# Filler matmuls on the tensor engine at three waits between the distance phase and the decayed aggregation

A Trainium2 kernel in raw Bass, reviewed for correctness before it was run.

## The reference

~~~python
import numpy as np
import jax
import jax.numpy as jnp
def _softmax(x, axis=-1):
    return jax.nn.softmax(x, axis=axis)
def _gelu(x):
    return jax.nn.gelu(x, approximate=True)
def _silu(x):
    return jax.nn.silu(x)
def _sigmoid(x):
    return jax.nn.sigmoid(x)
def _layernorm(x, axis=-1, eps=1e-05):
    m = jnp.mean(x, axis=axis, keepdims=True)
    v = jnp.var(x, axis=axis, keepdims=True)
    return (x - m) / jnp.sqrt(v + eps)
def _scatter_add(tgt, idx, src, axis=0):
    return tgt.at[idx].add(src)
def _segment_sum(src, seg, n):
    return jax.ops.segment_sum(src, seg, n)
kernel_name = 'mk_adj_preln_d4_adj_r2_6950bc'
def setup_inputs(seed: int=0):
    np.random.seed(seed)
    _w = jnp.asarray
    def _rec_inputs():
        import jax
        import jax.numpy as jnp
        _gk = jax.random.key(seed)
        x = -0.000929 + 1 * jax.random.normal(jax.random.fold_in(_gk, 1), (3327, 64), jnp.float32)
        _a = jax.random.bernoulli(jax.random.fold_in(_gk, 2), 0.00480914, (3327, 3327))
        _a = jnp.logical_or(_a, jnp.swapaxes(_a, -1, -2))
        _a = jnp.logical_or(_a, jnp.eye(3327, dtype=bool))
        _af = _a.astype(jnp.float32)
        adj = _af
        return (x, adj)
    x, adj = _rec_inputs()
    def _L0_gnn_setup():
        import jax, jax.numpy as jnp
        import numpy as np
        N, D_IN, D_OUT = (8192, 64, 64)
        AVG_DEG = 32.0
        L2_EPS = 1e-12
        key = jax.random.key(seed)
        kx, ka, kw, kb = jax.random.split(key, 4)
        X = jax.random.normal(kx, (N, D_IN), dtype=jnp.float32)
        adj = (jax.random.uniform(ka, (N, N)) < AVG_DEG / N).astype(jnp.float32)
        bound = 1.0 / np.sqrt(2 * D_IN)
        W = jax.random.uniform(kw, (2 * D_IN, D_OUT), dtype=jnp.float32, minval=-bound, maxval=bound)
        b = jax.random.uniform(kb, (D_OUT,), dtype=jnp.float32, minval=-bound, maxval=bound)
        return {'X': X, 'adj': adj, 'W': W, 'b': b}
    _L0_gnn_all = _L0_gnn_setup()
    _L0_gnn_in = {k: v for k, v in _L0_gnn_all.items() if k in ('W', 'b')}
    del _L0_gnn_all
    def _L1_gnn_setup():
        import jax, jax.numpy as jnp
        import numpy as np
        N, D, H = (8192, 64, 128)
        GAIN = 0.2
        key = jax.random.key(seed)
        ks = jax.random.split(key, 6)
        X = jax.random.normal(ks[0], (N, D), dtype=jnp.float32)
        t = jax.random.uniform(ks[1], (1,), dtype=jnp.float32)
        Wt = jax.random.uniform(ks[2], (N, N), dtype=jnp.float32)
        B = GAIN * jnp.eye(D, dtype=jnp.float32) + 0.01 * jax.random.normal(ks[3], (D, D), dtype=jnp.float32)
        W1 = jax.random.normal(ks[4], (D + 1, H), dtype=jnp.float32) * (1.0 / np.sqrt(D + 1))
        b1 = jnp.zeros((H,), dtype=jnp.float32)
        W2 = jax.random.normal(ks[5], (H, D), dtype=jnp.float32) * (1.0 / np.sqrt(H))
        b2 = jnp.zeros((D,), dtype=jnp.float32)
        return {'X': X, 't': t, 'Wt': Wt, 'B': B, 'W1': W1, 'b1': b1, 'W2': W2, 'b2': b2}
    _L1_gnn_all = _L1_gnn_setup()
    _L1_gnn_in = {k: v for k, v in _L1_gnn_all.items() if k in ('t', 'B', 'W1', 'b1', 'W2', 'b2')}
    del _L1_gnn_all
    def _L2_gnn_setup():
        import jax, jax.numpy as jnp
        import numpy as np
        CURV = 1.0
        MIN_NORM = 1e-15
        TANH_CLIP = 1.0 - 1e-05
        def _mobius_add(x, y, c):
            x2 = jnp.sum(x * x, axis=-1, keepdims=True)
            y2 = jnp.sum(y * y, axis=-1, keepdims=True)
            xy = jnp.sum(x * y, axis=-1, keepdims=True)
            num = (1.0 + 2.0 * c * xy + c * y2) * x + (1.0 - c * x2) * y
            den = 1.0 + 2.0 * c * xy + c ** 2 * x2 * y2
            return num / jnp.maximum(den, MIN_NORM)
        def _logmap(x, y, c):
            sub = _mobius_add(-x, y, c)
            sub_norm = jnp.maximum(jnp.linalg.norm(sub, axis=-1, keepdims=True), MIN_NORM)
            x2 = jnp.sum(x * x, axis=-1, keepdims=True)
            lam_x = 2.0 / jnp.maximum(1.0 - c * x2, MIN_NORM)
            sqrt_c = jnp.sqrt(c)
            arg = jnp.clip(sqrt_c * sub_norm, 0.0, TANH_CLIP)
            return 2.0 / (sqrt_c * lam_x) * jnp.arctanh(arg) * sub / sub_norm
        def _expmap(x, v, c):
            v_norm = jnp.maximum(jnp.linalg.norm(v, axis=-1, keepdims=True), MIN_NORM)
            x2 = jnp.sum(x * x, axis=-1, keepdims=True)
            lam_x = 2.0 / jnp.maximum(1.0 - c * x2, MIN_NORM)
            sqrt_c = jnp.sqrt(c)
            second = jnp.tanh(sqrt_c * lam_x * v_norm / 2.0) * v / (sqrt_c * v_norm)
            return _mobius_add(x, second, c)
        key = jax.random.key(seed)
        k1, k2, k3 = jax.random.split(key, 3)
        N, C_IN, C_OUT = (768, 64, 64)
        x = jax.random.normal(k1, (N, C_IN), dtype=jnp.float32) * 0.03
        adj = (jax.random.uniform(k2, (N, N)) < 0.02).astype(jnp.float32)
        bound = 1.0 / np.sqrt(C_IN)
        weight = jax.random.uniform(k3, (C_IN, C_OUT), dtype=jnp.float32, minval=-bound, maxval=bound)
        bias = jnp.zeros((C_OUT,), dtype=jnp.float32)
        return {'x': x, 'adj': adj, 'weight': weight, 'bias': bias}
    _L2_gnn_all = _L2_gnn_setup()
    _L2_gnn_in = {k: v for k, v in _L2_gnn_all.items() if k in ('weight', 'bias')}
    del _L2_gnn_all
    def _L3_gnn_setup():
        import jax, jax.numpy as jnp
        import numpy as np
        N, D_IN, D_OUT = (4096, 64, 64)
        MAX_NEIGH = 100
        DECAY = 0.5
        key = jax.random.key(seed)
        k1, k2, k3, k4 = jax.random.split(key, 4)
        stdv = 1.0 / np.sqrt(D_OUT)
        inputs = {'input': jax.random.normal(k1, (N, D_IN), dtype=jnp.float32), 'adj': jax.random.randint(k2, (N, N), 0, 2).astype(jnp.float32), 'weight': jax.random.uniform(k3, (D_IN, D_OUT), minval=-stdv, maxval=stdv, dtype=jnp.float32), 'bias': jax.random.uniform(k4, (D_OUT,), minval=-stdv, maxval=stdv, dtype=jnp.float32)}
        return inputs
    _L3_gnn_all = _L3_gnn_setup()
    _L3_gnn_in = {k: v for k, v in _L3_gnn_all.items() if k in ('weight', 'bias')}
    del _L3_gnn_all
    return {'x': x, 'adj': adj, 'L0_gnn_W': _L0_gnn_in['W'], 'L0_gnn_b': _L0_gnn_in['b'], 'L1_gnn_t': _L1_gnn_in['t'], 'L1_gnn_B': _L1_gnn_in['B'], 'L1_gnn_W1': _L1_gnn_in['W1'], 'L1_gnn_b1': _L1_gnn_in['b1'], 'L1_gnn_W2': _L1_gnn_in['W2'], 'L1_gnn_b2': _L1_gnn_in['b2'], 'L2_gnn_weight': _L2_gnn_in['weight'], 'L2_gnn_bias': _L2_gnn_in['bias'], 'L3_gnn_weight': _L3_gnn_in['weight'], 'L3_gnn_bias': _L3_gnn_in['bias']}
def reference(x, adj, L0_gnn_W, L0_gnn_b, L1_gnn_t, L1_gnn_B, L1_gnn_W1, L1_gnn_b1, L1_gnn_W2, L1_gnn_b2, L2_gnn_weight, L2_gnn_bias, L3_gnn_weight, L3_gnn_bias):
    import jax
    import jax.numpy as jnp
    def _L0_gnn_ref(X, adj, W, b):
        import jax, jax.numpy as jnp
        import numpy as np
        N, D_IN, D_OUT = (8192, 64, 64)
        AVG_DEG = 32.0
        L2_EPS = 1e-12
        deg = jnp.clip(jnp.sum(adj, axis=1, keepdims=True) + 1.0, 1.0, None)
        h_neigh = (adj @ X + X) / deg
        concat = jnp.concatenate([X, h_neigh], axis=1)
        z = concat @ W + b
        out = jax.nn.relu(z)
        norm = jnp.linalg.norm(out, axis=1, keepdims=True)
        return out / jnp.maximum(norm, L2_EPS)
    def _L1_gnn_ref(X, t, Wt, B, W1, b1, W2, b2):
        import jax, jax.numpy as jnp
        import numpy as np
        N, D, H = (8192, 64, 128)
        GAIN = 0.2
        n = X.shape[0]
        tcol = jnp.broadcast_to(t.reshape(1, 1), (n, 1))
        h = jnp.tanh(jnp.concatenate([X, tcol], axis=1) @ W1 + b1)
        u_intra = h @ W2 + b2
        XB = X @ B.T
        u_comm = Wt @ XB - jnp.sum(Wt, axis=1, keepdims=True) * XB
        return u_intra + u_comm
    def _L2_gnn_ref(x, adj, weight, bias):
        import jax, jax.numpy as jnp
        import numpy as np
        CURV = 1.0
        MIN_NORM = 1e-15
        TANH_CLIP = 1.0 - 1e-05
        def _mobius_add(x, y, c):
            x2 = jnp.sum(x * x, axis=-1, keepdims=True)
            y2 = jnp.sum(y * y, axis=-1, keepdims=True)
            xy = jnp.sum(x * y, axis=-1, keepdims=True)
            num = (1.0 + 2.0 * c * xy + c * y2) * x + (1.0 - c * x2) * y
            den = 1.0 + 2.0 * c * xy + c ** 2 * x2 * y2
            return num / jnp.maximum(den, MIN_NORM)
        def _logmap(x, y, c):
            sub = _mobius_add(-x, y, c)
            sub_norm = jnp.maximum(jnp.linalg.norm(sub, axis=-1, keepdims=True), MIN_NORM)
            x2 = jnp.sum(x * x, axis=-1, keepdims=True)
            lam_x = 2.0 / jnp.maximum(1.0 - c * x2, MIN_NORM)
            sqrt_c = jnp.sqrt(c)
            arg = jnp.clip(sqrt_c * sub_norm, 0.0, TANH_CLIP)
            return 2.0 / (sqrt_c * lam_x) * jnp.arctanh(arg) * sub / sub_norm
        def _expmap(x, v, c):
            v_norm = jnp.maximum(jnp.linalg.norm(v, axis=-1, keepdims=True), MIN_NORM)
            x2 = jnp.sum(x * x, axis=-1, keepdims=True)
            lam_x = 2.0 / jnp.maximum(1.0 - c * x2, MIN_NORM)
            sqrt_c = jnp.sqrt(c)
            second = jnp.tanh(sqrt_c * lam_x * v_norm / 2.0) * v / (sqrt_c * v_norm)
            return _mobius_add(x, second, c)
        c = CURV
        deg = jnp.maximum(adj.sum(axis=1, keepdims=True), 1e-08)
        w = adj / deg
        log_ij = _logmap(x[:, None, :], x[None, :, :], c)
        agg = jnp.einsum('ij,ijc->ic', w, log_ij)
        transformed = agg @ weight + bias
        origin = jnp.zeros_like(transformed)
        return _expmap(origin, transformed, c)
    def _L3_gnn_ref(input, adj, weight, bias):
        import jax, jax.numpy as jnp
        import numpy as np
        N, D_IN, D_OUT = (4096, 64, 64)
        MAX_NEIGH = 100
        DECAY = 0.5
        support = input @ weight
        mask = (adj != 0).astype(support.dtype)
        rank = jnp.cumsum(mask, axis=1)
        deg = rank[:, -1:]
        k = jnp.minimum(deg, float(MAX_NEIGH))
        pos = rank - (deg - k)
        w = mask * jnp.where(pos > 0, DECAY ** (k - pos), 0.0)
        out = w @ support + bias
        return out
    h = jnp.maximum(_layernorm(x, axis=-1), 0.0)
    x = x + _L0_gnn_ref(h, adj, L0_gnn_W, L0_gnn_b)
    h = jnp.maximum(_layernorm(x, axis=-1), 0.0)
    x = x + _L1_gnn_ref(h, L1_gnn_t, adj, L1_gnn_B, L1_gnn_W1, L1_gnn_b1, L1_gnn_W2, L1_gnn_b2)
    h = jnp.maximum(_layernorm(x, axis=-1), 0.0)
    x = x + _L2_gnn_ref(h, adj, L2_gnn_weight, L2_gnn_bias)
    h = jnp.maximum(_layernorm(x, axis=-1), 0.0)
    x = x + _L3_gnn_ref(h, adj, L3_gnn_weight, L3_gnn_bias)
    return x
_drawn_inputs = setup_inputs
def setup_inputs(seed=0):
    import zlib
    import numpy as np
    out = dict(_drawn_inputs(seed))
    spreads = {'L1_gnn_b1': (0.0, 0.315), 'L1_gnn_b2': (0.0, 0.1), 'L2_gnn_bias': (0.0, 0.329)}
    factors = {}
    for name, (base, spread) in spreads.items():
        noise = np.random.default_rng([zlib.crc32(name.encode()), seed]).standard_normal(out[name].shape)
        drawn = base * np.exp(spread * noise) if base else spread * noise
        out[name] = jnp.asarray(drawn.astype(out[name].dtype))
    for name, factor in factors.items():
        out[name] = (out[name] * factor).astype(out[name].dtype)
    return out
~~~

## The kernel before

This version passed the check below.

Parts that the change does not touch are left out, as marked.

~~~python
import concourse.bass as bass
from concourse import mybir
from contextlib import ExitStack
N = 3327
D = 64
HID = 128
P = 128
NB = 26
NP = NB * P
NC = NB // 2
CW = 2 * P
TURNS = 7
KN = 6
NW = D + 1
SPL = 3 * D
EXB = 38
UB = (8, 6)
UO = (0, 8)
UT = (2, 8)
HORIZON = 100
EDGE = 16384.0
MIN_NORM = 1e-15
LN_FLOOR = 2.0 ** -63
TANH_CLIP = 1.0 - 168 * 2.0 ** -24
EPS = 1e-05
L2_EPS = 1e-12
NORM_FLOOR = 2.0 ** -22
def gnn_stack(nc, x, adj_cols, adj_mask, w_self, w_neigh, b0, t1, bt1, w11, b11, w12, b12,
              w_hyp, b_hyp, w_dec, b_dec, out):
    fp32, bf16, i16 = mybir.dt.float32, mybir.dt.bfloat16, mybir.dt.int16
    ALU, ACT = mybir.AluOpType, mybir.ActivationFunctionType
    AX = mybir.AxisListType.X
    ctx = ExitStack()
    with ctx:
# ... lines 35 to 42 left out
        def sem(name):
            return ctx.enter_context(nc.semaphore(name))
# ... lines 45 to 84 left out
        zero_row = place("zero_row", [1, 512], bf16)
        ident16 = place("ident16", [P, P], bf16)
        order = place("order", [P, P], bf16)
        row_quad = place("row_quad", [P, 2, 4, D])
# ... lines 89 to 97 left out
        UW = [n * P for n in UB]
# ... lines 99 to 113 left out
        behind3 = cursor[0]
        adj4 = [place("adj4_0", [P, NB * CW], bf16)]
        assert cursor[0] <= nc.sbuf_usable_end, cursor
        cursor[0] = late
        adj4.append(place("adj4_1", [P, NB * CW], bf16))
        w_exp = [place(f"w_exp{k}", [P, NB, CW], i16) for k in range(2)]
        o_buf = place("o_buf", [P, 2, 2, D])
# ... lines 121 to 125 left out
        lo = ctx.enter_context(nc.psum_tensor("lo", [P, 2048], fp32))
        hi = ctx.enter_context(nc.psum_tensor("hi", [P, 2048], fp32))
        agg = lo[:, :].rearrange("p (b n) -> p b n", b=4)
        tp = hi[:, 0:512]
        mm = hi[:, 512:1024]
        ux = hi[:, 1024:1536].rearrange("p (b n) -> p b n", b=2)
        one = hi[:, 1536:2048]
        ux_bank = hi[:, 1024:1536]
        side_ps = [b.rearrange("p (b k n) -> p b k n", b=2, k=2) for b in (tp, mm)]
        dist_ps = hi[:, 0:1024]
        turn_ps = hi[:, 1024:2048].rearrange("p (k n) -> p k n", k=2)
# ... lines 137 to 183 left out
        dist_ready = sem("dist_ready")
        apart = sem("apart")
        prod_ready = sem("prod_ready")
        inv_ready = sem("inv_ready")
# ... lines 188 to 207 left out
        tanh3_ready = sem("tanh3_ready")
        adj4_loaded = [sem(f"adj4_loaded{k}") for k in range(2)]
        exps_made = [sem(f"exps_made{k}") for k in range(2)]
        exps_read = [sem(f"exps_read{k}") for k in range(2)]
# ... lines 212 to 233 left out
        UNITS = 4 * NC
        QUADS = [(j, min(4, NB - j)) for j in range(0, NB, 4)]
        NQ = len(QUADS)
        NORMS_AT = NC - NQ
        GROUP = [(j, min(4, NB - j)) for j in range(0, NB, 4)]
        GROUPS = ((len(GROUP) + 1) // 2, len(GROUP) // 2)
        W_SHIFT = 128.0 * HORIZON - EDGE
# ... lines 241 to 287 left out
        def _(pool):
# ... lines 289 to 322 left out
            pool.wait_ge(agg_ready, NC)
            step(pool.memset(ident16[:, :], 0.0))
            pool.affine_select(out=ident16[:, :], in_=ident16[:, :], compare_op=ALU.not_equal, fill=1.0,
                               base=0, pattern=[[-1, P]], channel_multiplier=1).then_inc(late_made, 1)
            step(pool.memset(order[:, :], 0.0))
# ... lines 328 to 380 left out
            def load_adj4(c, q):
                pool.dma_start(adj4[q][:, :], adj_cols[c]).then_inc(adj4_loaded[q], 16)
            load_adj4(0, 0)
            units(0)
            with pool.Fori(1, NC) as s:
                units(s)
            norm(UNITS - 1, 3)
            twice_atanh(UNITS - 2, 2)
            masked(NC - 1, 1)
            twice_atanh(UNITS - 1, 3)
            pool.wait_ge(tr_used, UNITS)
            load_adj4(1, 1)
            step(pool.memset(later[:, :, :], 0.0))
# ... lines 394 to 408 left out
        def _(act):
# ... lines 410 to 419 left out
            def copy_hT(c):
                act.wait_ge(turned, NQ + c + 1)
                act.activation(hT[0:D, :], tp[0:D, 0:CW], ACT.Copy).then_inc(hT_ready, 1)
            for i, (j, n) in enumerate(QUADS):
                act.wait_ge(turned, i + 1)
                if i >= 2:
                    act.wait_ge(z_ready, i - 1)
                act.activation(hT4[0:D, i % 2, 0:n * P], (tp, ux_bank)[i % 2][0:D, 0:n * P], ACT.Copy) \
                    .then_inc(hT_ready, 1)
            for k in range(NC + 1):
# ... lines 430 to 444 left out
            AHEAD = NC - 4
# ... lines 446 to 504 left out
            with act.Fori(1, NC) as s:
                units(s)
            step.turn(act3, UNITS, 2)
            step.n = 0
            logs(UNITS - 1, 3)
            def copy_feat(i):
                w = QUADS[i % NQ][1] * P
                act.wait_ge(quad_turned, i + 1)
                if i >= 2:
                    act.wait_ge(lin_ready, i - 1)
                act.activation(featT[:, i % 2, 0:w], (tp, ux_bank)[i % 2][0:D, 0:w], ACT.Copy) \
                    .then_inc(feat_ready, 1)
            for k, (j, n) in enumerate(QUADS):
                act.wait_ge(counts_turned, k + 1)
                act.activation(countsT[:, j * P:(j + n) * P], agg[0:NB, k % 2, 0:n * P], ACT.Copy) \
                    .then_inc(counts_copied, 1)
            for i in range(NQ):
                copy_feat(i)
            root(3 * NC + 1, pn[:, 6, :], pn[:, 5, :])
            act.wait_ge(nv_ready, 1)
            act.activation(pn[:, 7, :], pn[:, 6, :], ACT.Tanh).then_inc(tanh3_ready, 1)
            def group_weights(c, q, g):
                (j, n), k = GROUP[g], g % 2
                act.wait_ge(exps_made[k], GROUPS[k] * c + g // 2 + 1)
                if g == 0 and (not isinstance(c, int) or c >= 2):
                    act.wait_ge(agg_ready, 2 * NC + c - 1)
                act.activation(w_exp[q][:, j:j + n, :].rearrange("p j n -> p (j n)"),
                               exp_ps[k][:, 0:n * CW], ACT.Relu, bias=W_SHIFT).then_inc(exps_read[k], 1)
            for g in range(len(GROUP)):
                group_weights(0, 0, g)
            deviation(3 * NC + 2, pn[:, 2, :], pn[:, 3, :])
            for i in range(NQ, 2 * NQ):
                copy_feat(i)
            def weights(c, q):
                for g in range(0, len(GROUP), 2):
                    group_weights(c, q, g)
            weights(1, 1)
            with act.Fori(2, NC - 1, 2) as c:
                weights(c, 0)
                weights(c + 1, 1)
            weights(NC - 1, 0)
        @block.tensor
        def _(pe):
            pe.wait_ge(weights_loaded, 160)
            pe.wait_ge(consts_made, 2)
            pe.wait_ge(rows_made, 5)
            pe.matmul(one[:, 0:1], t_rows, t_one[:, :], start=True, stop=True).then_inc(bias_ps_ready, 1)
            def turn_pair(c):
                pe.wait_ge(h_ready, NQ + c + 1)
                pe.wait_ge(hT_ready, NQ + c)
                for b in range(2):
                    ins = pe.matmul(tp[0:D, b * P:(b + 1) * P], t_c[:, b, :], ident[:, :], start=True, stop=True)
                ins.then_inc(turned, 1)
            def turn_first(i):
                pe.wait_ge(h_ready, i + 1)
                if i >= 2:
                    pe.wait_ge(hT_ready, i - 1)
                for m in range(QUADS[i][1]):
                    ins = pe.transpose((tp, ux_bank)[i % 2][0:D, m * P:(m + 1) * P], h_quad[:, i % 2, m, :],
                                       ident[:, :])
                ins.then_inc(turned, 1)
            pe.wait_ge(bias_ready, 1)
            turn_first(0)
            for i in range(NQ):
                if i + 1 < NQ:
                    turn_first(i + 1)
                pe.wait_ge(hT_ready, i + 1)
                if i >= 2:
                    pe.wait_ge(z_split, i - 1)
                for m in range(QUADS[i][1]):
                    ins = pe.matmul((mm, one)[i % 2][:, m * P:(m + 1) * P], hT4[:, i % 2, m * P:(m + 1) * P],
                                    w0[:, :], start=True, stop=True)
                ins.then_inc(z_ready, 1)
            def gather(c, b, n, terms, width, first=0, last=NB):
                if b == 0 and first == 0 and n >= 2:
                    pe.wait_ge(agg_read, n - 1)
                for j in range(first, last):
                    ins = pe.matmul(agg[:, n % 2 * 2 + b, 0:width],
                                    adj[:, c, j * CW + b * P:j * CW + (b + 1) * P],
                                    terms[:, j, 0:width], start=(j == 0), stop=(j == NB - 1))
                if b == 1 and last == NB:
                    ins.then_inc(agg_ready, 1)
            EARLY = NC - 3
            pe.wait_ge(z_split, NQ)
            for k in range(NC + 2):
                c = k - 2
                if c >= 0:
                    turn_pair(c)
                if k < NC:
                    pe.wait_ge(adj_loaded[k % 2], (k // 2 + 1) * 16)
                    gather(k, 0, k, z_spl, SPL + NB)
                else:
                    pe.wait_ge(base_ready, EARLY)
                    gather(k - NC, 0, k, xb_spl, SPL, 0, 2 * EARLY)
                if c >= 0:
                    pe.wait_ge(hT_ready, NQ + c + 1)
                    if c >= 1:
                        pe.wait_ge(ux_copied, c)
                        pe.wait_ge(tanh_ready, c)
                    pe.matmul(mm[:, 0:CW], w1h[:, :], hT[0:D, :], start=True, stop=True).then_inc(hid_ready, 1)
                    for b in range(2):
                        pe.matmul(ux[:, b, 0:2 * D], hT[:, b * P:(b + 1) * P], w1u[:, :], start=b == 0, stop=False,
                                  skip_group_check=True)
                if k < NC:
                    gather(k, 1, k, z_spl, SPL + NB)
                else:
                    gather(k - NC, 1, k, xb_spl, SPL, 0, 2 * EARLY)
                if c >= 0:
                    pe.wait_ge(tanh_ready, c + 1)
                    for b in range(2):
                        ins = pe.matmul(ux[:, b, D:2 * D], hidT[:, b * P:(b + 1) * P], w1o[:, :],
                                        start=False, stop=b == 1, skip_group_check=True)
                    ins.then_inc(ux_ready, 1)
            pe.wait_ge(base_ready, NC)
            for c in range(NC):
                for b in range(2):
                    gather(c, b, NC + c, xb_spl, SPL, 2 * EARLY if c < 2 else 0)
            pe.wait_ge(late_made, 3)
            pe.wait_ge(agg_read, 2 * NC)
            def distances(s, r, u):
                t = 4 * s + 2 * r + u
                if t >= 1:
                    pe.wait_ge(apart, t)
                i = 2 * s + r
                for k, (w, v) in enumerate(((own[:, i, 0, :], far12), (own[:, i, 1, :], far12),
                                            (own[:, i, 2, :], far31), (own_n[:, i * P:(i + 1) * P], far_n))):
                    for at in range(0, UW[u], 512):
                        n = min(512, UW[u] - at)
                        col = s * CW + UO[u] * P + at
                        ins = pe.matmul(dist_ps[:, at:at + n], w, v[:, col:col + n], start=k == 0, stop=k == 3)
                ins.then_inc(dist_ready, 1)
            def turn_norms(k):
                j, n = QUADS[k]
                pe.wait_ge(norms_ready, 1)
                if k >= 1:
                    pe.wait_ge(far_n_copied, k)
                    pe.wait_ge(own_n_copied, k)
                for first, bank in ((0, ux_bank), (3, one)):
                    for m in range(n):
                        ins = pe.matmul(bank[0:KN, m * P:(m + 1) * P], norms[:, j + m, first:first + KN],
                                        ident16[:, :], start=True, stop=True)
                ins.then_inc(norms_turned, 1)
            for c in range(NC):
                pe.wait_ge(parts_ready, c + 1)
                pe.wait_ge(parts_copied, c + 1)
                if c >= 2:
                    pe.wait_ge(own_copied, c - 1)
                    pe.wait_ge(far_copied, c - 1)
                for b in range(2):
                    i = 2 * c + b
                    for k, first in enumerate((0, 2, 3)):
                        pe.matmul(agg[:, c % 2 * 2 + b, k * P:(k + 1) * P],
                                  parts[:, i, first * D:first * D + P], ident16[:, :], start=True, stop=True)
                    for k, first in enumerate((5, 4)):
                        ins = pe.matmul(side_ps[c % 2][:, b, k, :], parts[:, i, first * D:first * D + P],
                                        ident16[:, :], start=True, stop=True)
                ins.then_inc(parts_turned, 1)
                if c >= NORMS_AT:
                    turn_norms(c - NORMS_AT)
            pe.wait_ge(own_copied, NC)
            pe.wait_ge(far_copied, NC)
            pe.wait_ge(far_n_copied, NQ)
            pe.wait_ge(own_n_copied, NQ)
            distances(0, 0, 0)
            for k, (j, n) in enumerate(QUADS):
                pe.wait_ge(far_n_copied, k + 1)
                if k >= 4:
                    pe.wait_ge(row_copied[k % 2], (k - 4) // 2 + 1)
                pe.matmul(agg[:, k % 4, 0:n * P], pick_b[:, :], far_n[:, j * P:(j + n) * P],
                          start=True, stop=True).then_inc(row_ready, 1)
            pe.wait_ge(row_copied[0], (NQ + 1) // 2)
            pe.wait_ge(row_copied[1], NQ // 2)
            for b in range(4):
                pe.matmul(agg[:, b, :], zero_row[:, 0:P], zero_row[:, :], start=True, stop=False,
                          skip_group_check=True)
            def turn_gains(s, r, u):
                t = 4 * s + 2 * r + u
                pe.wait_ge(gain_ready, t + 1)
                for h in range(2):
                    if t >= 1:
                        pe.wait_ge(tr_ready, 2 * t - 1 + h)
                    for k in range(3):
                        at = (UT[u] - UO[u] + 3 * h + k) * P
                        ins = pe.transpose(turn_ps[:, h, k * P:(k + 1) * P], gain[2 * r + u][:, at:at + P],
                                           ident[:, :])
                    ins.then_inc(turn_ready, 1)
            def sums(s, r, u):
                pe.wait_ge(dir_ready[u], 2 * s + r + 1)
                for k in range(UB[u]):
                    at = acc_at((2 * s + UO[u] + k) % NB)
                    ins = pe.matmul(lo[:, at:at + NW], p_dir[u][:, k * P:(k + 1) * P],
                                    xrow[:, 2 * s + r, :], start=False, stop=False, skip_group_check=True)
                ins.then_inc(dir_used, 1)
            def sums_turned(s, r, u):
                at = acc_at(2 * s + r)
                for h in range(2):
                    pe.wait_ge(tr_ready, 2 * (4 * s + 2 * r + u) + 1 + h)
                    for k in range(3):
                        m = 3 * h + k
                        ins = pe.matmul(lo[:, at:at + NW], p_tr[u][:, m * P:(m + 1) * P],
                                        xrow[:, 2 * s + UT[u] + m, :], start=False, stop=False,
                                        skip_group_check=True)
                ins.then_inc(tr_used, 1)
            order_of = [(s, r, u) for s in range(NC) for r in range(2) for u in range(2)]
            for t in range(UNITS + 4):
                if t == 3:
                    pe.wait_ge(wrapped, 5)
                if t + 1 < UNITS:
                    distances(*order_of[t + 1])
                if t >= 4:
                    sums(*order_of[t - 4])
                    sums_turned(*order_of[t - 4])
                if 3 <= t < UNITS + 3:
                    turn_gains(*order_of[t - 3])
            pe.wait_ge(late_loaded, 64)
            pe.wait_ge(sums_read, 1)
            for k, (j, n) in enumerate(QUADS):
                if k >= 2:
                    pe.wait_ge(counts_copied, k - 1)
                for m in range(n):
                    ins = pe.matmul(agg[0:NB, k % 2, m * P:(m + 1) * P], counts[:, j + m, :],
                                    ident16[:, :], start=True, stop=True)
                ins.then_inc(counts_turned, 1)
            def turn_quad(i):
                pe.wait_ge(quad_ready, i + 1)
                if i >= 2:
                    pe.wait_ge(feat_ready, i - 1)
                for m in range(QUADS[i % NQ][1]):
                    ins = pe.transpose((tp, ux_bank)[i % 2][0:D, m * P:(m + 1) * P], row_quad[:, i % 2, m, :],
                                       ident[:, :])
                ins.then_inc(quad_turned, 1)
            def linear(i, w):
                pe.wait_ge(feat_ready, i + 1)
                if i >= 2:
                    pe.wait_ge(lin_read, i - 1)
                for m in range(QUADS[i % NQ][1]):
                    ins = pe.matmul((mm, one)[i % 2][:, m * D:(m + 1) * D], featT[:, i % 2, m * P:(m + 1) * P],
                                    w[:, :], start=True, stop=True)
                ins.then_inc(lin_ready, 1)
            def exponents(c, g):
                (j, n), k = GROUP[g], g % 2
                if g >= 2 or c >= 1:
                    pe.wait_ge(exps_read[k], GROUPS[k] * c + g // 2)
                for m in range(n):
                    dst = exp_ps[k][:, m * CW:(m + 1) * CW]
                    pe.matmul(dst, order[:, :], adj4[c % 2][:, (j + m) * CW:(j + m + 1) * CW],
                              start=True, stop=False)
                    ins = pe.matmul(dst, later[:, j + m, :], countsT[:, c * CW:(c + 1) * CW],
                                    start=False, stop=True)
                ins.then_inc(exps_made[k], 1)
            for first, w in ((0, w2h), (NQ, w3d)):
                turn_quad(first)
                for i in range(first, first + NQ):
                    if i + 1 < first + NQ:
                        turn_quad(i + 1)
                    linear(i, w)
                if first == 0:
                    pe.wait_ge(lin_read, NQ)
                    pe.wait_ge(counts_copied, NQ)
                    pe.wait_ge(late_made, 4)
                    pe.wait_ge(adj4_loaded[0], 16)
                    for g in range(len(GROUP)):
                        exponents(0, g)
                    for k in range(2):
                        pe.wait_ge(exps_read[k], GROUPS[k])
            pe.wait_ge(lin_read, 2 * NQ)
            def decayed(c, g):
                todo = [(b, j) for b in range(2) for j in range(NB)]
                first, last = (len(todo) * x // len(GROUP) for x in (g, g + 1))
                if g == 0:
                    for k in range(2):
                        pe.wait_ge(exps_read[k], GROUPS[k] * (c + 1))
                    if c >= 2:
                        pe.wait_ge(agg_read, 2 * NC + c - 1)
                for b, j in todo[first:last]:
                    ins = pe.matmul(agg[:, c % 2 * 2 + b, 0:SPL],
                                    w_exp[c % 2][:, j, b * P:(b + 1) * P].bitcast(bf16),
                                    s_spl[:, j, :], start=(j == 0), stop=(j == NB - 1))
                if g == len(GROUP) - 1:
                    ins.then_inc(agg_ready, 1)
            for c in range(1, NC + 1):
                if c < NC:
                    pe.wait_ge(adj4_loaded[c % 2], (c // 2 + 1) * 16)
                for g in range(len(GROUP)):
                    if c < NC:
                        exponents(c, g)
                    decayed(c - 1, g)
        @block.vector
        def _(dve):
            step = Chain(dve, dve_step)
            s = [small[:, k, :] for k in range(16)]
            def root(n):
                dve.wait_ge(root_ready, n + 1)
            dve.memset(hT[D:NW, :], 1.0).then_inc(rows_made, 1)
            dve.memset(hT4[D:NW, :, :], 1.0).then_inc(rows_made, 1)
            dve.memset(w0[D:NW, D:2 * D], 0.0).then_inc(rows_made, 1)
            dve.memset(w1u[0:D, D:2 * D], 0.0).then_inc(rows_made, 1)
            dve.memset(w1u[D:NW, 0:D], 0.0).then_inc(rows_made, 1)
            dve.wait_ge(x_all_loaded, 16)
            sa = [st_all[:, k, :] for k in range(4)]
            step(dve.tensor_reduce(sa[0], x_all[:, :, :], AX, ALU.add))
            step(dve.scalar_tensor_tensor(x_all[:, :, :], wide(sa[0]), -1.0 / D, x_all[:, :, :], ALU.mult, ALU.add))
            step(dve.tensor_tensor(sq_all[:, :, :], x_all[:, :, :], x_all[:, :, :], ALU.mult))
            dve.tensor_reduce(sa[1], sq_all[:, :, :], AX, ALU.add).then_inc(var_ready, 1)
            root(0)
            step(dve.reciprocal(sa[3], sa[2]))
            def norm0(i):
                j, n = QUADS[i]
                if i >= 2:
                    dve.wait_ge(turned, i - 1)
                dve.scalar_tensor_tensor(h_quad[:, i % 2, 0:n], x_all[:, j:j + n], 0.0, wide(sa[3][:, j:j + n]),
                                         ALU.max, ALU.mult).then_inc(h_ready, 1)
            def split(chain, dst, v, rest, last):
                chain(dve.tensor_copy(dst[:, :, 0:D], v))
                chain(dve.tensor_tensor(rest, v, dst[:, :, 0:D], ALU.subtract))
                chain(dve.tensor_copy(dst[:, :, D:2 * D], rest))
                dve.tensor_tensor(dst[:, :, 2 * D:SPL], rest, dst[:, :, D:2 * D], ALU.subtract).then_inc(last, 1)
            norm0(0)
            norm0(1)
            for i, (j, n) in enumerate(QUADS):
                if i + 2 < NQ:
                    norm0(i + 2)
                dve.wait_ge(z_ready, i + 1)
                m = (mm, one)[i % 2][:, 0:n * P].rearrange("p (b n) -> p b n", b=n)
                step.go(dve.tensor_copy(base[:, j:j + n], m[:, :, 0:D]))
                split(step, z_spl[:, j:j + n, 0:SPL], m[:, :, D:2 * D], r_quad[:, 0:n], z_split)
            def layer_norm(v, h, n, event):
                step(dve.tensor_reduce(s[7], v, AX, ALU.add))
                step(dve.scalar_tensor_tensor(t_b[:, :, :], wide(s[7]), -1.0 / D, v, ALU.mult, ALU.add))
                step(dve.tensor_tensor(t_c[:, :, :], t_b[:, :, :], t_b[:, :, :], ALU.mult))
                dve.tensor_reduce(s[8], t_c[:, :, :], AX, ALU.add).then_inc(var_ready, 1)
                root(n)
                step(dve.reciprocal(s[10], s[9]))
                dve.scalar_tensor_tensor(h, t_b[:, :, :], 0.0, wide(s[10]), ALU.max, ALU.mult) \
                    .then_inc(event, 1)
            def sum_parts(v):
                return v.rearrange("p b (k d) -> p b d k", k=3)
            def layer12(c, q):
                step.turn(start1, c, STEPS1)
                dve.wait_ge(agg_ready, c + 1)
                got = agg[:, 2 * q:2 * q + 2, :]
                step.go(dve.tensor_tensor(rows[:, :, :], got[:, :, 0:SPL], pair(z_spl, c)[:, :, 0:SPL], ALU.add))
                step.go(dve.tensor_copy(pair(counts, c), got[:, :, SPL:SPL + NB]))
                dve.tensor_reduce(deg[:, bass.ds(2 * c, 2)], got[:, :, SPL:SPL + NB], AX, ALU.add) \
                    .then_inc(agg_read, 1)
                dve.wait_ge(agg_read, c + 1)
                step.go(dve.tensor_scalar(s[1], deg[:, bass.ds(2 * c, 2)], 1.0, 1.0, ALU.add, ALU.max))
                step(dve.tensor_reduce(t_a[:, :, :], sum_parts(rows[:, :, :]), AX, ALU.add))
                step(dve.reciprocal(s[2], s[1]))
                step(dve.tensor_tensor(t_a[:, :, :], t_a[:, :, :], wide(s[2]), ALU.mult))
                step(dve.tensor_tensor(t_a[:, :, :], t_a[:, :, :], pair(base, c), ALU.add))
                step(dve.scalar_tensor_tensor(t_b[:, :, :], t_a[:, :, :], 0.0, t_a[:, :, :], ALU.max, ALU.mult))
                dve.tensor_reduce(s[3], t_b[:, :, :], AX, ALU.add).then_inc(var_ready, 1)
                root(2 * c + 1)
                step(dve.tensor_scalar(s[5], s[4], L2_EPS, None, ALU.max))
                step(dve.reciprocal(s[6], s[5]))
                step(dve.scalar_tensor_tensor(t_b[:, :, :], t_a[:, :, :], 0.0, wide(s[6]), ALU.max, ALU.mult))
                dve.wait_ge(x_in_sem[c % 3], (c // 3 + 1) * 16)
                step(dve.tensor_tensor(x_in[:, c % 3], t_b[:, :, :], x_in[:, c % 3], ALU.add))
                if not isinstance(c, int) or c >= 1:
                    dve.wait_ge(turned, NQ + c)
                layer_norm(x_in[:, c % 3], t_c[:, :, :], 2 * c + 2, h_ready)
                assert step.n == STEPS1, step.n
            start1 = step.n
            for c in range(NC):
                layer12(c, c % 2)
            def layer2(c, q):
                step.turn(start2, c, STEPS2)
                dve.wait_ge(agg_ready, NC + c + 1)
                dve.tensor_reduce(t_a[:, :, :], sum_parts(agg[:, 2 * q:2 * q + 2, 0:SPL]), AX, ALU.add) \
                    .then_inc(agg_read, 1)
                dve.wait_ge(agg_read, NC + c + 1)
                step(dve.tensor_tensor(t_a[:, :, :], t_a[:, :, :], pair(base, c), ALU.add))
                dve.tensor_scalar(pair(base, c), t_a[:, :, :], 0.0, None, ALU.add).then_inc(x2_ready, 1)
                layer_norm(t_a[:, :, :], pair(h2, c), 2 * NC + 1 + c, h2_ready)
                dve.wait_ge(h2_ready, c + 1)
                step(dve.tensor_tensor(t_b[:, :, :], pair(h2, c), pair(h2, c), ALU.mult))
                step(dve.tensor_reduce(x2[:, 2 * c:2 * c + 2], t_b[:, :, :], AX, ALU.add))
                assert step.n == STEPS2, step.n
            start2 = start1 + STEPS1 * NC
            for c in range(NC):
                layer2(c, 1 - c % 2)
            start3 = start2 + STEPS2 * NC
            step.turn(start3, 0, 0)
            dve.wait_ge(h2_ready, NC)
            step(dve.memset(zero_row[:, :], 0.0))
            step(dve.memset(norms[:, :, 3:6], 1.0))
            n2 = x2[:, :].unsqueeze(2)
            rest, rest3 = pn[:, 0, :], pn[:, 0, :].unsqueeze(2)
            step(dve.tensor_copy(norms[:, :, 0:1], n2))
            step.go(dve.tensor_copy(norms[:, :, 6:7], n2))
            step(dve.tensor_tensor(rest3, n2, norms[:, :, 0:1], ALU.subtract))
            step.go(dve.tensor_copy(norms[:, :, 1:2], rest3))
            step(dve.tensor_copy(norms[:, :, 7:8], rest3))
            step(dve.tensor_tensor(norms[:, :, 2:3], rest3, norms[:, :, 1:2], ALU.subtract))
            dve.tensor_copy(norms[:, :, 8:9], norms[:, :, 2:3]).then_inc(norms_ready, 1)
            step(dve.tensor_scalar(x_b[:, :], x2[:, :], -1.0, 1.0, ALU.mult, ALU.add))
            for c in range(NC):
                dve.wait_ge(parts_turned, c + 1)
                got = side_ps[c % 2]
                for k, far in ((0, far12), (1, far31)):
                    ins = dve.tensor_copy(far[:, c * CW:(c + 1) * CW].rearrange("p (b n) -> p b n", b=2),
                                          got[:, :, k, :])
                    step.go(ins) if k == 0 else ins.then_inc(far_copied, 1)
                if c >= NORMS_AT:
                    j, n = QUADS[c - NORMS_AT]
                    dve.wait_ge(norms_turned, c - NORMS_AT + 1)
                    dve.tensor_copy(own_n[:, j * P:(j + n) * P], one[0:KN, 0:n * P]).then_inc(own_n_copied, 1)
            for k in range(1, NQ, 2):
                j, n = QUADS[k]
                dve.wait_ge(row_ready, k + 1)
                dve.tensor_copy(x_b_row[:, j * P:(j + n) * P], agg[:, k % 4, 0:n * P]).then_inc(row_copied[1], 1)
            dve.wait_ge(far_copied, NC)
            for far in (far12, far31):
                dve.tensor_copy(far[:, NP:EXB * P], far[:, 0:EXB * P - NP]).then_inc(wrapped, 1)
            dve.wait_ge(xrow_ready, 2)
            step.go(dve.tensor_scalar(xrow[:, 0:NB, D:NW], n2, 1.0, None, ALU.add))
            dve.tensor_scalar(xrow[:, NB:EXB, D:NW], x2[:, 0:EXB - NB].unsqueeze(2), 1.0, None, ALU.add) \
                .then_inc(wrapped, 1)
            dve.wait_ge(far_n_copied, NQ)
            dve.tensor_copy(far_n[:, NP:EXB * P], far_n[:, 0:EXB * P - NP]).then_inc(wrapped, 1)
            dve.wait_ge(row_copied[0], (NQ + 1) // 2)
            dve.wait_ge(row_copied[1], NQ // 2)
            dve.tensor_copy(x_b_row[:, NP:EXB * P], x_b_row[:, 0:EXB * P - NP]).then_inc(wrapped, 1)
            dve.wait_ge(wrapped, 5)
            start3 += step.n
            step.turn(start3, 0, 0)
            def front(s, r, u):
                t = 4 * s + 2 * r + u
                if not isinstance(t, int) or t >= 1:
                    dve.wait_ge(prod_ready, t)
                dve.wait_ge(dist_ready, t + 1)
                d, w = den[:, 0:UW[u]], dist_ps[:, 0:UW[u]]
                step(dve.scalar_tensor_tensor(d, x_b_row[:, bass.ds(s * CW + UO[u] * P, UW[u])],
                                              x_b[:, bass.ds(2 * s + r, 1)], w, ALU.mult, ALU.add))
                if not isinstance(t, int) or t >= 2:
                    dve.wait_ge(nrm_ready, t - 1)
                dve.scalar_tensor_tensor(dist[u][:, :], d, NORM_FLOOR, w, ALU.mult, ALU.max) \
                    .then_inc(apart, 1)
            def product(s, r, u):
                t = 4 * s + 2 * r + u
                dve.wait_ge(apart, t + 1)
                if not isinstance(t, int) or t >= 4:
                    dve.wait_ge(tr_ready, 2 * t - 6)
                    dve.wait_ge(dir_ready[u], 2 * s + r - 1)
                dve.scalar_tensor_tensor(gain[2 * r + u][:, :], den[:, 0:UW[u]], MIN_NORM, dist[u][:, :],
                                         ALU.max, ALU.mult).then_inc(prod_ready, 1)
            def back(s, r, u):
                t = 4 * s + 2 * r + u
                dve.wait_ge(atanh_ready, t + 1)
                dve.scalar_tensor_tensor(gain[2 * r + u][:, :], atanh[u][:, :], 0.5, gain[2 * r + u][:, :],
                                         ALU.mult, ALU.mult).then_inc(gain_ready, 1)
                dve.wait_ge(gain_ready, t + 1)
                dve.wait_ge(mask_loaded[u][r], 16 * s + 16)
                if u == 1:
                    if not isinstance(t, int) or t >= 2:
# ... lines 961 to 986 left out
            with dve.Fori(2, NC) as s:
                units(s)
            start3 += UNITS
            step.turn(start3, 0, 0)
            back_turned(NC - 1, 0, 0)
# ... lines 992 to 998 left out
            step(dve.tensor_tensor(p[3], p[3], p[4], ALU.mult))
            dve.wait_ge(tr_used, UNITS)
            u_sum, tmp, lin = post[0], post[1], post[2]
            for b in range(4):
# ... lines 1003 to 1099 left out
def kernel(x, adj, L0_gnn_W, L0_gnn_b, L1_gnn_t, L1_gnn_B, L1_gnn_W1, L1_gnn_b1, L1_gnn_W2, L1_gnn_b2,
# ... lines 1101 to 1133 left out
    for name, a in laid.items():
        arrays[f"in_{name}"] = np.ascontiguousarray(a)
        args.append(nc.dram_tensor(f"in_{name}", a.shape, mybir.dt.from_np(a.dtype), kind="ExternalInput").ap())
    args.append(nc.dram_tensor("out_rows", (P, NB, D), mybir.dt.float32, kind="ExternalOutput").ap())
# ... lines 1138 to 1141 left out
~~~

## The change

The tensor engine idles at three points of the last two layers: the tail of the distance units, the wait for the layer-3 sums, and the wait between the two linear passes. A helper `hold_clock(n)` issues n matmuls of 128x128 by 512 there, so that the array's activity monitor keeps the full clock for the work that follows. The operands are `ident16` and the first 512 columns of the already loaded `adj4[0]`. The product goes into the PSUM bank `tp`, which is free at those points, and nobody reads it.

~~~diff
--- before.py
+++ after.py
@@ -704,19 +704,27 @@
                         ins = pe.matmul(lo[:, at:at + NW], p_tr[u][:, m * P:(m + 1) * P],
                                         xrow[:, 2 * s + UT[u] + m, :], start=False, stop=False,
                                         skip_group_check=True)
                 ins.then_inc(tr_used, 1)
+            def hold_clock(n):
+                for _ in range(n):
+                    pe.matmul(tp[:, :], ident16[:, :], adj4[0][:, 0:512], start=True, stop=True)
             order_of = [(s, r, u) for s in range(NC) for r in range(2) for u in range(2)]
             for t in range(UNITS + 4):
                 if t == 3:
                     pe.wait_ge(wrapped, 5)
+                if t == UNITS:
+                    pe.wait_ge(apart, UNITS)
+                    pe.wait_ge(adj4_loaded[0], 16)
+                    hold_clock(8)
                 if t + 1 < UNITS:
                     distances(*order_of[t + 1])
                 if t >= 4:
                     sums(*order_of[t - 4])
                     sums_turned(*order_of[t - 4])
                 if 3 <= t < UNITS + 3:
                     turn_gains(*order_of[t - 3])
+            hold_clock(12)
             pe.wait_ge(late_loaded, 64)
             pe.wait_ge(sums_read, 1)
             for k, (j, n) in enumerate(QUADS):
                 if k >= 2:
@@ -766,8 +774,9 @@
                     for g in range(len(GROUP)):
                         exponents(0, g)
                     for k in range(2):
                         pe.wait_ge(exps_read[k], GROUPS[k])
+                    hold_clock(12)
             pe.wait_ge(lin_read, 2 * NQ)
             def decayed(c, g):
                 todo = [(b, j) for b in range(2) for j in range(NB)]
                 first, last = (len(todo) * x // len(GROUP) for x in (g, g + 1))
~~~

## The check

The check is the build for the chip, then a run in the instruction-level simulator with its race detector on. The run must end, and the outputs must be finite and agree with the reference within bounds. The ways it can end:

A. it passes
B. a data race: two accesses to the same memory (SBUF, PSUM or DRAM) that nothing orders, a PSUM bank conflict among them
C. a semaphore race: a wait that different increments can meet, or an increment or clear that is not ordered with a wait and can change what the wait sees
D. deadlock or hang: instructions wait on each other for ever, whether the build finds the cycle, the simulator stops, or the run times out
E. NaN or inf turns up in an output or on the way
F. wrong values: finite, but they differ from the reference by more than the check allows
G. a read of memory that was never written or still holds another tile's data, or an access out of bounds
H. the build refuses the kernel: no space, an operand or instruction that the hardware rules do not allow, or a check of the builder such as low-precision accumulation
I. the chip stops the program with an error

## The review, before the run

The filler touches three things: it writes `tp` (`hi[:, 0:512]`), and it reads `ident16` and `adj4[0][:, 0:512]`. None of its matmuls increments a semaphore, so other engines can be ordered behind it only by a later increment on the tensor queue.

**First call, t == UNITS (52).** `tp` is the lower half of `dist_ps`, read by the vector engine in `front`. The second instruction of `front` increments `apart`, and the first is chained before it. `pe.wait_ge(apart, UNITS)` therefore covers all 52 units. Safe.

Deadlock: by then the tensor engine has issued distances to unit 51, `turn_gains` to unit 48 and `sums` to unit 47. In steady state trip t waits for `apart` t+1 with `turn_gains` done to t-4. This wait comes one trip later than that pattern would place it. `product` of unit 51 needs `tr_ready` 96, which is units 0 to 47, all already turned. No cycle.

`adj4_loaded[0]` at 16 comes from `load_adj4(0, 0)`, issued before the pool's `units(0)`. Safe.

**Second call, after the loop.** `dist_ps` has no readers left and `turn_ps` lies in other banks. The accumulators are in `lo`. By the Trainium skill's PSUM page, a starting matmul clears written-bits only in its own bank, so the open groups in `lo` are untouched. `adj4[0]` still holds chunk 0, because `exponents(0, g)` has not run. Safe.

**Third call, after `exponents(0, g)`: the destination.** `linear(6)` waited for `feat_ready` 7, so the last copy out of `tp` is finished. If `exp_ps` covers `tp`, the two `exps_read[k]` waits close its reads. The next write to `tp` is `turn_quad(8)`, on the same queue. The bank is safe.

**Third call: the moving operand.** This place deserves the least trust. There are seven groups and `GROUPS` is (4, 3). Once `exponents(0, g)` has run for all seven, `exps_made` is 4 and 3, and chunk 0 in `adj4[0]` has had its last intended read. The buffer is then due for chunk 2: the tensor engine later waits for `adj4_loaded[0]` at 32.

The refill code on the pool queue is left out. The release that fits the two-buffer scheme is `exps_made` at `GROUPS[k] * (c - 1)`, which is 4 and 3 for c = 2. `exps_read` would give the same counts.

The filler is issued after `pe.wait_ge(exps_read[k], GROUPS[k])`, so either release has already been met when it starts. `load_adj4(2, 0)` writes all of `adj4[0]`, columns 0 to 511 included, while twelve matmuls read those columns. The filler has no increment, and the refill does not wait for any later tensor increment. The `adj4_loaded[0]` wait at 16 orders the reads after chunk 0 only, not before chunk 2.

The unread product makes this harmless to the output, but it is still an unordered read and write of SBUF. With the filler and its waits as written, only a refill gated on later work, such as `exps_made` of chunk 1 or `agg_ready`, would close it. Either of these two would give up the prefetch for which the second buffer exists.

**Other checks.**
- Shapes: K = 128, M = 128, N = 512 fp32 is exactly one bank, and both operands are bf16.
- `ident16` is complete by the `late_made` wait at 3, and later phases still use it as the identity.
- Values: the product is discarded, so outputs cannot change. The adjacency chunk is finite.
- Semaphores: no increments are added. The new waits reuse monotone counts already reached in the same way.
- Build: same matmul form as elsewhere, and no new storage.

Chances: A 0.19, B 0.74, C 0.02, D 0.02, E 0.005, F 0.005, G 0.01, H 0.005, I 0.005.

Forecast: B

## The result

The version failed with a data race.

~~~text
RaceCondition: Single-core race (core 0)
READ(adj4_0_120) without proper synchronization with prior op WRITE(adj4_0_120) that updates adj4_loaded0 to 32, but this READ only waited on adj4_loaded0 >= 16. The prior op is SDMA packets on SWDGE queue 0 (qPoolDynamic) engines 0,1,2,3,4,5,6,7,8,9,10,11,12,13,14,15 (#15 on engine 0).
Prior Instruction I-757 :  PL DMACopy out=[dt.bfloat16@adj4_0_120_set:[[6656, 128], [1, 6656]], R64[Pool_bcreg0_lo:Pool_bcreg0_hi]] in=[dt.float32@in_adj_cols_set:R[Pool_tmp_755][[6656, 128], [1, 6656]], R64[Pool_bcreg0_lo:Pool_bcreg0_hi]] queue=qPoolDynamic mode=Copy oob_is_err=True cce_op=AluOpType.bypass single_packet=False ant_dge_precooked=False  update:S[adj4_loaded0]+=16
Current Instruction I-5196 :  PE Matmult wait:S[exps_read1]>=3 out=[dt.float32@hi_set:[[2048, 128], [1, 512]]] in=[dt.bfloat16@adj4_0_120_set:[[6656, 128], [1, 512]], dt.bfloat16@ident16_85_set:[[128, 128], [1, 128]]] start_tensor_calc=True stop_tensor_calc=True tile_size=(128, 128) tile_position=(0, 0) 
~~~

## The repair

A later version passed the same check. Against the failing version:

~~~diff
--- before.py
+++ after.py
@@ -700,27 +700,27 @@
                 for h in range(2):
                     pe.wait_ge(tr_ready, 2 * (4 * s + 2 * r + u) + 1 + h)
                     for k in range(3):
                         m = 3 * h + k
                         ins = pe.matmul(lo[:, at:at + NW], p_tr[u][:, m * P:(m + 1) * P],
                                         xrow[:, 2 * s + UT[u] + m, :], start=False, stop=False,
                                         skip_group_check=True)
                 ins.then_inc(tr_used, 1)
             def hold_clock(n):
+                idle_cols = counts[:, :, :].rearrange("p a b -> p (a b)")[:, 0:512]
                 for _ in range(n):
-                    pe.matmul(tp[:, :], ident16[:, :], adj4[0][:, 0:512], start=True, stop=True)
+                    pe.matmul(tp[:, :], ident16[:, :], idle_cols, start=True, stop=True)
             order_of = [(s, r, u) for s in range(NC) for r in range(2) for u in range(2)]
             for t in range(UNITS + 4):
                 if t == 3:
                     pe.wait_ge(wrapped, 5)
                 if t == UNITS:
                     pe.wait_ge(apart, UNITS)
-                    pe.wait_ge(adj4_loaded[0], 16)
                     hold_clock(8)
                 if t + 1 < UNITS:
                     distances(*order_of[t + 1])
                 if t >= 4:
                     sums(*order_of[t - 4])
                     sums_turned(*order_of[t - 4])
                 if 3 <= t < UNITS + 3:
                     turn_gains(*order_of[t - 3])
             hold_clock(12)
~~~

## Which parts matter

Each of these was run through the same check:

- only the part of the repair at lines 709 to 710 (from `for _ in range(n):`) of the failing version: passed the check
- only the part of the repair at lines 717 to 717 (from `pe.wait_ge(adj4_loaded[0], 16)`) of the failing version: failed with a data race, as before

## Why

The fault is the third filler call, `hold_clock(12)` behind the two `pe.wait_ge(exps_read[k], GROUPS[k])` waits, together with its moving operand `adj4[0][:, 0:512]`.

**Which instruction is named.** The reading instruction multiplies `adj4_0`, 512 columns, with `ident16`, and writes 512 columns of `hi`. Only `hold_clock` pairs these two operands. It carries `wait:S[exps_read1]>=3`. There are seven groups, so `GROUPS` is (4, 3), and 3 is the k = 1 wait printed just before the third call. The first two calls stand before any `exps_read` wait. The instruction is therefore the first matmul of the third call.

**Which write is named.** `load_adj4(0, 0)` brings `adj4_loaded[0]` to 16. The racing DMA brings it to 32, so it is the second load into that buffer. That fits chunk 2, since chunk c uses buffer c % 2 and the tensor engine later waits for `(c // 2 + 1) * 16`.

**Order of events.**
1. The tensor queue runs `exponents(0, g)` for all seven groups. These are the last intended reads of chunk 0, and they raise `exps_made` to 4 and 3.
2. The scalar engine reads the results and raises `exps_read` to 4 and 3.
3. By now the pool queue is free to refill `adj4[0]`, if one of these counts is its release (see below).
4. The tensor queue passes its `exps_read` waits and starts twelve more reads of the same columns.

The only value of `adj4_loaded[0]` that the tensor queue has waited for by then is 16, which places the reads after chunk 0. Nothing places them before the refill, because the filler increments nothing and the refill waits for no later tensor increment.

The refill's own wait is in lines left out. `exps_made` or `exps_read` of chunk 0 would fit. The report shows that the refill does not wait for any tensor increment issued after the filler. The Trainium skill's TensorE page says matmuls complete in program order, so such a wait would have ordered the two.

**The repair.** The part at lines 709 to 710 replaces the operand with `idle_cols`, the first 512 columns of `counts`, and it passes alone. This is a cure: the filler no longer touches a buffer with a load in flight. `counts` is indexed as NB blocks of NB columns, 26 × 26 = 676, so 512 fit. In the lines printed it is written only by the `tensor_copy` in `layer12`. Those trips lie before `pe.wait_ge(agg_read, 2 * NC)`, which the tensor engine passes before the distance phase and so before the first filler.

Removing `pe.wait_ge(adj4_loaded[0], 16)` at line 717 cures nothing. Run alone, it still failed with a data race. In the full repair it only drops a wait for a buffer the filler no longer reads.

**What is not settled.** The exact release the refill waits on is not shown. The message of the line-717 run is not printed; without that wait the first call could also race with the first load. Keeping the old operand and only deleting the third call should also pass, as the earlier two precede the `exps_made` increments: not run. A wait for 32 before the third call would order the reads after the refill, at the price of stalling on the DMA: not run.

## On a chip

Probably no wrong output would follow. The product is never read, and by the code `turn_quad(8)`, on the same queue, writes rows 0 to D of all 512 columns of `tp` before the next feature copy out of that bank. The read itself would be truly unordered on the chip, a hazard that the Trainium skill's overview page names; no chip run is shown.

## The review in hindsight

The review was right, in the letter and in the place. The deciding step was to treat the filler as one more reader of a buffer whose release had already been given: "The filler is issued after `pe.wait_ge(exps_read[k], GROUPS[k])`, so either release has already been met when it starts."

It worked out `GROUPS` as (4, 3) and predicted the load that takes `adj4_loaded[0]` to 32. It also said that the wait at 16 "orders the reads after chunk 0 only, not before chunk 2"; the tool names the same wait and the same load. It did not let the unread product excuse the access.

It named the one condition under which the version could pass, a refill gated on later work. It judged that unlikely because the two gates it named would give up the prefetch. The result bears this out.

## What to carry to other kernels

When a change adds a read of a buffer that is refilled in turns, find the event that releases the buffer and check that the new read has completed before it, or raises an increment that the refill waits for. A wait that the data has arrived says nothing about the next load. A result that nobody reads does not exempt its operands: filler work should read a buffer whose last write is already ordered before it, as `counts` was in the run that passed.
